# A change to a kernel

A Trainium2 kernel in raw Bass. Each change is traced through the code before it is run; then its result is given, and at the end why.

## The inputs

From the reference program:

~~~python
kernel_name = 'mk_perceiver_d4_seqx_r8_7ef273'
~~~

The reference program's inputs, by name, type and shape:

~~~text
x: float32 [64, 32, 128]
ctx_1024: float32 [64, 257, 128]
L0_xattn_W1: float32 [128, 128]
L0_xattn_b1: float32 [128]
L0_xattn_W2: float32 [128, 128]
L0_xattn_b2: float32 [128]
L0_xattn_gamma: float32 [128]
L0_xattn_beta: float32 [128]
L0_attn_A_log: float32 [128, 16]
L0_attn_D_param: float32 [128]
L0_attn_W_delta: float32 [128, 128]
L0_attn_b_delta: float32 [128]
L0_attn_W_B: float32 [128, 16]
L0_attn_W_C: float32 [128, 16]
L0_attn_W_router: float32 [128, 4]
L0_attn_Wg: float32 [4, 128, 256]
L0_attn_Wu: float32 [4, 128, 256]
L0_attn_Wd: float32 [4, 256, 128]
L0_attn_wn_exp: float32 [4, 256]
L0_attn_norm_w: float32 [128]
L0_ffn_router_w: float32 [128, 4]
L0_ffn_router_b: float32 [4]
L0_ffn_wq: float32 [4, 128, 128]
L0_ffn_bq: float32 [4, 128]
L0_ffn_wk: float32 [4, 128, 128]
L0_ffn_bk: float32 [4, 128]
L0_ffn_wv: float32 [4, 128, 128]
L0_ffn_bv: float32 [4, 128]
L0_ffn_wo: float32 [4, 128, 128]
L0_ffn_bo: float32 [4, 128]
L1_xattn_edge_index: int32 [2, 16]
L1_xattn_Wq: float32 [128, 128]
L1_xattn_bq: float32 [128]
L1_xattn_Wk: float32 [128, 128]
L1_xattn_bk: float32 [128]
L1_xattn_Wv: float32 [128, 128]
L1_xattn_bv: float32 [128]
L1_attn_w_q: float32 [128, 128]
L1_attn_w_k: float32 [128, 128]
L1_attn_w_v: float32 [128, 128]
L1_attn_w_o: float32 [128, 128]
L1_ffn_w12: float32 [8, 256, 128]
L1_ffn_w3: float32 [8, 128, 128]
L1_ffn_shared_w1: float32 [512, 128]
L1_ffn_shared_w2: float32 [512, 128]
L1_ffn_shared_w3: float32 [128, 512]
L1_ffn_router_w: float32 [8, 128]
L1_ffn_expert_bias: float32 [8]
L2_xattn_hW: float32 [128, 128]
L2_xattn_hb: float32 [128]
L2_xattn_cW: float32 [128, 128]
L2_xattn_cb: float32 [128]
L2_xattn_qW: float32 [128, 128]
L2_xattn_qb: float32 [128]
L2_xattn_kW: float32 [128, 128]
L2_xattn_kb: float32 [128]
L2_xattn_vW: float32 [128, 128]
L2_xattn_vb: float32 [128]
L2_xattn_oW: float32 [128, 128]
L2_xattn_ob: float32 [128]
L2_attn_wq: float32 [128, 128]
L2_attn_bq: float32 [128]
L2_attn_wk: float32 [128, 128]
L2_attn_bk: float32 [128]
L2_attn_wv: float32 [128, 128]
L2_attn_bv: float32 [128]
L2_attn_wo: float32 [128, 128]
L2_attn_bo: float32 [128]
L2_ffn_gate_w: float32 [16, 128]
L2_ffn_w1: float32 [16, 128, 512]
L2_ffn_w2: float32 [16, 512, 128]
L3_xattn_ln1_g: float32 [128]
L3_xattn_ln1_b: float32 [128]
L3_xattn_ln2_g: float32 [128]
L3_xattn_ln2_b: float32 [128]
L3_xattn_Wq: float32 [128, 1024]
L3_xattn_Wkv: float32 [128, 2048]
L3_xattn_Wo: float32 [1024, 128]
L3_attn_w_qkvw: float32 [128, 512]
L3_attn_w_out: float32 [128, 128]
L3_ffn_ln1_g: float32 [128]
L3_ffn_ln1_b: float32 [128]
L3_ffn_ln2_g: float32 [128]
L3_ffn_ln2_b: float32 [128]
L3_ffn_Wq: float32 [128, 128]
L3_ffn_Wk: float32 [128, 128]
L3_ffn_Wv: float32 [128, 128]
L3_ffn_Wo: float32 [128, 128]
L3_ffn_Wg: float32 [128, 8]
L3_ffn_W1: float32 [8, 128, 512]
L3_ffn_b1: float32 [8, 512]
L3_ffn_W2: float32 [8, 512, 128]
L3_ffn_b2: float32 [8, 128]
~~~

## The kernel

This version passes the check below. Parts that the changes do not touch are left out, as marked.

~~~python
from contextlib import ExitStack
import numpy as np
import concourse.bass as bass
from concourse import mybir
F32 = mybir.dt.float32
BF16 = mybir.dt.bfloat16
I32 = mybir.dt.int32
ALU = mybir.AluOpType
ACT = mybir.ActivationFunctionType
AXX = mybir.AxisListType.X
P = 128
NB, S, D = 64, 32, 128
# ... lines 13 to 17 left out
U = 257
# ... lines 19 to 21 left out
NG = H // HG
# ... lines 23 to 38 left out
KIND = {"outsq": "square", "ffn_relu": "relu", "gelu": "relu", "expA": "soft", "soft_exp": "exp", "high": "parts",
# ... lines 40 to 44 left out
        "mean": "ms", "totals": "ms", "zero": "cleared", "ones_row": "cleared", "second_dve": "second",
# ... lines 46 to 73 left out
    def due(self, *events):
        out = {}
        for event in events:
            if event is None:
                continue
            name, key = event
            if any(isinstance(k, int) and k < 0 for k in (key if isinstance(key, tuple) else (key,))):
                continue
            sem, value = ("any", 1) if self.tally.dry else self.tally.at[event]
            if value > max(self.seen.get(sem, 0), out.get(sem, 0)):
                out[sem] = value
        if self.tally.dry:
            return []
        self.seen.update(out)
        return [(self.tally.sem(sem), value) for sem, value in out.items()]
class Region:
    def __init__(self, arena, lo, hi):
        self.arena, self.lo, self.at, self.hi = arena, lo, lo, hi
# ... lines 92 to 148 left out
        self.arena = arena = stack.enter_context(nc.sbuf_tensor("arena", [P, ARENA], F32))
        self.PS = stack.enter_context(nc.psum_tensor("PS", [P, 8, 512], F32))
        keep = Region(arena, 0, 7200)
        self.X, self.XN = keep.take(NT, D), keep.take(NT, D)
# ... lines 153 to 175 left out
def norm_stats_dve(e, T, tag, q, src, eps, small, ready=None, twice=False, by_act=False, key=None):
# ... lines 177 to 204 left out
def norm_apply_dve(e, T, tag, q, dst, src, small, gamma=None, beta=None, twice=False, key=None):
# ... lines 206 to 228 left out
def norm_dve(e, T, tag, dst, src, eps, small, ready=None, gamma=None, beta=None, twice=False):
# ... lines 230 to 241 left out
def norm_pool(e, T, g, tag, small, twice=False, qs=range(NQ)):
# ... lines 243 to 246 left out
    norm_pool(e, T, g, tag, small, qs=(q,))
# ... lines 248 to 272 left out
def cols_pe(e, T, g, tag, src, free, banks, ready=None, warm=(0, 0, 0, 0), qs=range(NQ)):
# ... lines 274 to 291 left out
def cols_act(e, T, g, tag, dst, banks, by_position=False, qs=range(0, NQ, 2)):
# ... lines 293 to 297 left out
def cols_dve(e, T, g, tag, dst, banks, by_position=False, qs=range(1, NQ, 2)):
# ... lines 299 to 303 left out
def lin_pe(e, T, g, tag, w_, src, free, banks, ready, qs=range(NQ)):
# ... lines 305 to 311 left out
def lin_act(e, T, g, tag, dst, banks, bias=None, qs=range(0, NQ, 2)):
# ... lines 313 to 321 left out
def lin_dve(e, T, g, tag, dst, banks, bias=None, qs=range(1, NQ, 2)):
# ... lines 323 to 406 left out
def rows_to_x_dve(e, T, g, tag, b, q, bias=None, tmp=None):
# ... lines 408 to 428 left out
        norm_pool(e, T, self.g, self.n, self.g.small, qs=(q,))
    def start_dve(self, e, T, by_position=False):
# ... lines 431 to 437 left out
    def start_pe(self, e, T, free, fill=None):
# ... lines 439 to 443 left out
        cols_pe(e, T, g, self.n, g.XN, free, range(4), warm=warm, qs=range(NQ - 1))
        if fill is not None:
            fill()
        cols_pe(e, T, g, self.n, g.XN, free, range(4), warm=warm, qs=(NQ - 1,))
    def start_act(self, e, T, by_position=False):
# ... lines 449 to 458 left out
class CrossAttention:
# ... lines 460 to 500 left out
    def pe(self, e, T, free, ready, more, steps, idle, first=None):
# ... lines 502 to 566 left out
    def act(self, e, T, more, steps, first=None):
# ... lines 568 to 599 left out
    def dve(self, e, T, more, steps):
        tag, PS = self.tag, self.g.PS
        def maxima(i):
            st = self.st[i % 4]
            for w in T.due(("x_scores", (tag, i)), ("x_out", (tag, i - 4))):
                e.wait_ge(*w)
            e.tensor_reduce(st[:, 0:1], PS[:, i % 3, 0:U], AXX, ALU.max).then_inc(*T.step())
            for w in T.due(T.prev()):
                e.wait_ge(*w)
            if self.shift is None:
                e.tensor_scalar(st[:, 1:2], st[:, 0:1], -self.scale, None, ALU.mult).then_inc(*T.done("x_negmax", (tag, i)))
                return
            shift = self.shift[:, i:i + 1]
            e.scalar_tensor_tensor(out=st[:, 4:5], in0=st[:, 0:1], scalar=self.scale, in1=shift, op0=ALU.mult,
                                   op1=ALU.add).then_inc(*T.step())
            for w in T.due(T.prev()):
                e.wait_ge(*w)
            e.tensor_tensor(st[:, 1:2], shift, st[:, 4:5], ALU.subtract).then_inc(*T.done("x_negmax", (tag, i)))
# ... lines 618 to 630 left out
        maxima(0)
        for i in range(steps):
            if i + 1 < NT:
                maxima(i + 1)
# ... lines 635 to 690 left out
        cols_act(e, T, g, 0, g.XT, self.COLS, qs=(0,))
# ... lines 692 to 774 left out
class L0Attn(Layer):
# ... lines 776 to 778 left out
    def __init__(self, g):
# ... lines 780 to 785 left out
        self.rest = [room.take(QW) for _ in range(2)]
# ... lines 787 to 818 left out
    def pe(self, e, T):
# ... lines 820 to 841 left out
        def hidden(n, f):
# ... lines 843 to 845 left out
            for b, what, name, after in two[::-1] if f else two:
                for w in T.due(free[b], ("a0_y", q)):
                    e.wait_ge(*w)
                e.matmul(PS[:, b, :], W[what][:, at:at + P], self.yT[:, cut(q)], start=True, stop=True).then_inc(*T.done(name, (n, f)))
# ... lines 850 to 912 left out
    def act(self, e, T):
# ... lines 914 to 919 left out
        def prepare(q, k):
            c, r = cut(q), self.rest[q % 2]
# ... lines 922 to 1039 left out
    def dve(self, e, T):
# ... lines 1041 to 1045 left out
        def prepare(q, k):
            c, r = cut(q), self.rest[q % 2]
# ... lines 1048 to 1202 left out
class HeadStream:
    BANK, WIDE = 5, S + HG
    def __init__(self, g, tag, room, parts, xT, scale, OT, block=None, softcap=None):
# ... lines 1206 to 1213 left out
        self.rest = [room.take(H) for _ in range(2)]
# ... lines 1215 to 1286 left out
    def dve(self, e, T, more):
# ... lines 1288 to 1298 left out
        def divide(m):
            rest, both = self.rest[m % 2], PS[:, 7, 0:NG * self.WIDE].rearrange("p (n w) -> p n w", n=NG)
            for w in T.due(("h_average", (tag, m))):
                e.wait_ge(*w)
            e.reciprocal(rest.rearrange("p (n h) -> p n h", n=NG), both[:, :, S:]).then_inc(*T.step())
            for w in T.due(T.prev(), ("h_back", (tag, m - 2))):
                e.wait_ge(*w)
            e.tensor_tensor(self.mean[m % 2].rearrange("p (n h d) -> p n h d", n=NG, h=HG),
                            both[:, :, 0:S].rearrange("p n (h d) -> p n h d", h=HG),
                            spread(rest.rearrange("p (n h) -> p n h", n=NG), [P, NG, HG, HD], 3),
# ... lines 1309 to 1362 left out
    def pool(self, e, T, more, first=None, then=None):
# ... lines 1364 to 2072 left out
        before = None
# ... lines 2074 to 2138 left out
        before = None
# ... lines 2140 to 2274 left out
        self.before = [room.take(NT, E), room.take(NT, E)]
# ... lines 2276 to 2349 left out
        self.after.free = free
# ... lines 2351 to 2413 left out
        before, other = self.before
# ... lines 2415 to 2469 left out
class L3Cross(Layer):
# ... lines 2471 to 2514 left out
    def own(self, what, count=1):
        at = {"eps": 8, "minus": 9, "mixed": 16}[what]
# ... lines 2517 to 2968 left out
class L3Attn(Layer):
# ... lines 2970 to 2973 left out
    PASSES_AT = {0: (("first", 0), ("second", 0)), 1: (("sums", 0), ("first", 1)), 2: (("second", 1), ("sums", 1)),
# ... lines 2975 to 2979 left out
    MAXIMA_AT, TOTAL_AT, MIX_AT = {2: 0, 3: 1, 5: 2, 11: 3}, {5: 0, 7: 1, 10: 2, 14: 3}, {8: 0, 9: 1, 12: 2, 16: 3}
# ... lines 2981 to 3037 left out
    def passes_at(self, n):
        for q in range(self.LAST):
            for what, u in self.PASSES_AT.get(n - 16 * q - self.START, ()):
                yield what, self.NU * q + u
    def rest(self, table):
# ... lines 3043 to 3046 left out
    def store(self, e, T, q, half=None):
# ... lines 3048 to 3060 left out
    def fetch(self, e, T, q, half=None):
# ... lines 3062 to 3169 left out
        e.activation(self.a(U), self.a(U), ACT.Exp, scale=float(2 ** -0.5)).then_inc(*T.done("m3_exp", U))
    def step_act(self, e, T, n):
        for U in self.unit_at(n, self.EXP_AT):
# ... lines 3173 to 3178 left out
    def act(self, e, T):
# ... lines 3180 to 3182 left out
            for w in T.due(("m3_back_turned", q)):
                e.wait_ge(*w)
            e.copy(self.yT[q], PS[:, b, :]).then_inc(*T.done("m3_yT", q))
        for q in range(2):
            turned_back(q, q)
        self.apply_act(e, T, NT - 1)
        self.turned_act(e, T, NT - 1, 2)
        for k in (0, 2):
            self.features_act(e, T, self.LAST, k, 4 + k)
        for u in self.rest(self.EXP_AT):
            self.exp_act(e, T, self.unit(u))
        for u in range(self.NE):
            banks = PS[:, 4 * u:4 * u + 4, :]
            for w in T.due(("m3_less", u)):
                e.wait_ge(*w)
            e.activation(self.ex[u].rearrange("p j g -> p (j g)").rearrange("p (b n) -> p b n", b=4), banks, ACT.Exp,
                         scale=float(2 ** -0.5)).then_inc(*T.done("m3_exp", ("end", u)))
            if u == 0:
                e.activation(banks, banks, ACT.Exp, scale=float(2 ** -0.5)).then_inc(*T.done("m3_exp_again", u))
        for q in range(2, NQ):
            turned_back(q, q - 2)
    def pass_pool(self, e, T, what, U):
        NU = self.NU
        q = U // NU
        features = [("m3_z_act", (q, k)) for k in range(4)]
        a, b = self.a(U), self.b(U)
        a4, b4 = self.by_four(a), self.by_four(b)
        if what == "first":
            for w in T.due(*features, ("m3_mixed", U - 3)):
                e.wait_ge(*w)
            e.tensor_tensor(a4, spread(self.of(U, 0, 0), self.wide, 3), spread(self.of(U, 1, 0), self.wide, 2),
                            ALU.mult).then_inc(*T.done("m3_first", U))
        if what == "second":
            for w in T.due(*features, ("m3_mixed", U - 3)):
                e.wait_ge(*w)
            e.tensor_tensor(b4, spread(self.of(U, 0, 1), self.wide, 3), spread(self.of(U, 1, 1), self.wide, 2),
                            ALU.mult).then_inc(*T.done("m3_second_pool", U))
        if what == "sums":
            for w in T.due(("m3_first", U), ("m3_second_pool", U)):
                e.wait_ge(*w)
            e.tensor_tensor(a, a, b, ALU.add).then_inc(*T.done("m3_sums", U))
        if what == "less":
            x = self.least[:, U % NU, :].rearrange("p (j h) -> p j h", h=self.NP)
            for w in T.due(("m3_least", U), ("m3_sums", U)):
                e.wait_ge(*w)
            e.tensor_tensor(a4, a4, spread(x, self.wide, 3), ALU.subtract).then_inc(*T.done("m3_less_pool", U))
        if what == "weigh":
            for w in T.due(("m3_exp", U), ("m3_sums", U)):
                e.wait_ge(*w)
            e.tensor_tensor(b4, a4, spread(self.of(U, 2, 1), self.wide, 2), ALU.mult).then_inc(*T.done("m3_weighed", (U, 0)))
        if what == "weigh_more":
            for w in T.due(("m3_total", U), ("m3_weighed", (U, 0))):
                e.wait_ge(*w)
            e.tensor_tensor(a4, a4, spread(self.of(U, 2, 0), self.wide, 2), ALU.mult).then_inc(*T.done("m3_weighed", (U, 1)))
    def root_pool(self, e, T, t):
        g = self.g
        root_pool(e, T, g, g.small[:, t, 7:8], ("m3", t), ("norm_var", ("m3", t)))
        for w in T.due(("norm_root", ("m3", t))):
            e.wait_ge(*w)
        e.tensor_tensor(g.small[:, t, 1:2], g.small[:, t, 0:1], g.small[:, t, 7:8], ALU.mult).then_inc(*T.done("norm_shift", ("m3", t)))
    def step_pool(self, e, T, n):
        for what, U in self.passes_at(n):
            self.pass_pool(e, T, what, U)
        t = self.stats_at(n)
        if t is not None:
            self.root_pool(e, T, t)
    def pool(self, e, T):
        fence_before(e, T, self.n)
        features = [("m3_z_act", (self.LAST, 2)), ("m3_z_dve", (self.LAST, 3))]
        rest = [(what, self.unit(u)) for several in self.rest(self.PASSES_AT) for what, u in several]
        def products(u):
            for w in T.due(*features):
                e.wait_ge(*w)
            e.tensor_tensor(self.pa[u].rearrange("p j (h g) -> p j h g", g=self.NP), spread(self.at_end(u, 0, 0), self.wide_end, 3),
                            spread(self.at_end(u, 1, 0), self.wide_end, 2), ALU.mult).then_inc(*T.done("m3_first", ("end", u)))
        def weighed(u):
            for w in T.due(("m3_exp", ("end", u))):
                e.wait_ge(*w)
            for f in range(1 + u):
                m = e.tensor_tensor(self.by_four(self.vp[u][:, f, :]), self.ex[u].rearrange("p j (h g) -> p j h g", g=self.NP),
# ... lines 3263 to 3273 stand in the diff
        for q in range(self.LAST):
            self.after.begin_pool(e, T, q)
    def stats_dve(self, e, T, t):
        s, own = self.g.small[:, t, :], self.around.own
        for w in T.due(("k3_added", t)):
            e.wait_ge(*w)
        e.bn_stats(s[:, 0:6], self.g.X[:, t, :]).then_inc(*T.step())
        for w in T.due(T.prev()):
            e.wait_ge(*w)
        e.bn_aggr(s[:, 6:8], s[:, 0:6]).then_inc(*T.step())
        for w in T.due(T.prev()):
            e.wait_ge(*w)
        e.tensor_tensor(s[:, 0:1], own("minus"), s[:, 6:7], ALU.mult).then_inc(*T.step())
        e.tensor_tensor(s[:, 7:8], own("eps"), s[:, 7:8], ALU.add).then_inc(*T.done("norm_var", ("m3", t)))
    def maxima_dve(self, e, T, U):
        for w in T.due(("m3_sums", U), ("m3_less_pool", U - self.NU)):
            e.wait_ge(*w)
        e.tensor_reduce(self.least[:, U % self.NU, :], self.a(U).rearrange("p (r g) -> p r g", g=self.NP), AXX,
                        ALU.max).then_inc(*T.done("m3_least", U))
    def total_dve(self, e, T, U):
        total = self.total[:, U % self.NU, :]
        for w in T.due(("m3_exp", U)):
            e.wait_ge(*w)
        e.tensor_reduce(total, self.a(U).rearrange("p (r g) -> p r g", g=self.NP), AXX, ALU.add).then_inc(*T.done("m3_total", U))
    def mix_dve(self, e, T, U, sums):
# ... lines 3299 to 3304 stand in the diff
        e.tensor_reduce(sums, self.ab[U % 3].rearrange("p e (r g) -> p (e r) g", g=self.NP), AXX, ALU.add).then_inc(*T.step())
        for w in T.due(T.prev()):
            e.wait_ge(*w)
        e.tensor_tensor(mixed, mixed, spread(total, [P, 2, n], 1), ALU.mult).then_inc(*T.step())
        for w in T.due(T.prev(), (f"m3_back{q - 1}", (None, "out", 3, 1)) if q else None):
            e.wait_ge(*w)
        dst = self.o.rearrange("p h (j e) -> p e j h", e=2)[:, :, self.JU * u:self.JU * u + self.JU, :]
        for f in range(2):
            m = e.tensor_tensor(dst[:, f], mixed[:, f].rearrange("p (j h) -> p j h", h=self.NP), self.of(U, 3, f), ALU.mult)
        m.then_inc(*T.done("m3_mixed", U))
    def step_dve(self, e, T, n):
        for U in self.unit_at(n, self.MIX_AT):
            self.mix_dve(e, T, U, self.around.own("mixed", P))
        for U in self.unit_at(n, self.TOTAL_AT):
            self.total_dve(e, T, U)
        for U in self.unit_at(n, self.MAXIMA_AT):
            self.maxima_dve(e, T, U)
        t = self.stats_at(n)
        if t is not None:
            self.stats_dve(e, T, t)
    def dve(self, e, T):
        g, PS, NP, JE = self.g, self.g.PS, self.NP, self.JE
        fence_before(e, T, self.n)
        features = [("m3_z_act", (self.LAST, 2)), ("m3_z_dve", (self.LAST, 3))]
        def features_out(k):
            for w in T.due(("m3_z_out", (self.LAST, k)), ("m3_mixed", self.NU * (self.LAST - 2) + self.NU - 1)):
                e.wait_ge(*w)
            e.tensor_copy(self.z[self.LAST % 2][:, 4 * k:4 * k + 4, :], four(PS[:, 4 + k, :])).then_inc(*T.done("m3_z_dve", (self.LAST, k)))
        def products(u):
            for w in T.due(*features):
                e.wait_ge(*w)
            e.tensor_tensor(self.pb[u].rearrange("p j (h g) -> p j h g", g=NP), spread(self.at_end(u, 0, 1), self.wide_end, 3),
                            spread(self.at_end(u, 1, 1), self.wide_end, 2), ALU.mult).then_inc(*T.done("m3_second_dve", ("end", u)))
        def maxima(u):
            rows = PS[:, 4 * u:4 * u + 4, :].rearrange("p b (r g) -> p (b r) g", g=NP)
            for w in T.due(("m3_scores", u)):
                e.wait_ge(*w)
            e.tensor_reduce(self.least_end[:, u], rows, AXX, ALU.max, negate=True).then_inc(*T.done("m3_least", ("end", u)))
        def weigh(u):
            total = self.total_end[:, u]
            for w in T.due(("m3_exp", ("end", u))):
                e.wait_ge(*w)
            e.tensor_reduce(total, self.ex[u].rearrange("p j (h g) -> p (j h) g", h=NP), AXX, ALU.add).then_inc(*T.step())
            for w in T.due(T.prev()):
                e.wait_ge(*w)
            e.reciprocal(total, total).then_inc(*T.step())
            if u:
                return
            for w in T.due(("m3_exp_again", u)):
                e.wait_ge(*w)
            scores = PS[:, 4 * u:4 * u + 4, :].rearrange("p b (j h g) -> p (b j) h g", h=NP, g=NP)
            e.tensor_tensor(self.by_four(self.vp[u][:, 1, :]), scores, spread(self.at_end(u, 2, 1), self.wide_end, 2),
                            ALU.mult).then_inc(*T.step())
        def mix(u):
            total, mixed = self.total_end[:, u], PS[:, 4 * u, 0:2 * JE * NP]
            for w in T.due(("m3_weighed", ("end", u)), T.prev()):
                e.wait_ge(*w)
            e.tensor_reduce(mixed, self.vp[u].rearrange("p e (r g) -> p (e r) g", g=NP), AXX, ALU.add).then_inc(*T.step())
            mixed = mixed.rearrange("p (e r) -> p e r", e=2)
            for w in T.due(T.prev()):
                e.wait_ge(*w)
            e.tensor_tensor(mixed, mixed, spread(total, [P, 2, JE * NP], 1), ALU.mult).then_inc(*T.step())
            for w in T.due(T.prev(), (f"m3_back{self.LAST - 1}", (None, "out", 3, 1))):
                e.wait_ge(*w)
            dst = self.o.rearrange("p h (j e) -> p e j h", e=2)[:, :, JE * u:JE * u + JE, :]
            for f in range(2):
                m = e.tensor_tensor(dst[:, f], mixed[:, f].rearrange("p (j h) -> p j h", h=NP), self.at_end(u, 3, f), ALU.mult)
            m.then_inc(*T.done("m3_mixed", ("end", u)))
        def residual(q, b):
            x = self.rows_of(q)
            for w in T.due(("m3_rows", q)):
                e.wait_ge(*w)
            e.tensor_tensor(x, four(PS[:, b, :]), x, ALU.add).then_inc(*T.done("m3_added", q))
            for w in T.due(("m3_added", q)):
                e.wait_ge(*w)
            self.after.begin_dve(e, T, q)
        self.stats_dve(e, T, NT - 1)
        mixes, totals, maximas = ([self.unit(u) for u in self.rest(x)] for x in (self.MIX_AT, self.TOTAL_AT, self.MAXIMA_AT))
        self.total_dve(e, T, totals[0])
        self.maxima_dve(e, T, maximas[0])
        features_out(1)
# ... lines 3386 to 3398 stand in the diff
        mix(1)
        residual(2, 0)
        for q in range(NQ - 1):
            self.after.begin_rows_dve(e, T, q)
        residual(3, 1)
class L3Ffn(Layer):
    n, ends, E, F, K = 11, 12, 8, 512, 2
    ROW = D + 2
    TILES = (2 * NTOK - E) // P + E
    WIDTH = F + 4 * D + 4
    RING, SLOTS, LEAD = 8, 12, 5
    EARLY = NT * (D + 8)
    BANKS = (5, 5, 5), (5, 5, 5), (5, 5, 2), (3, 7, 3)
    def __init__(self, g):
        self.g = g
        E, W = self.E, g.W
        early = Region(g.arena, ARENA - self.EARLY, ARENA)
        self.small, self.hr = early.take(NT, 8), early.take(NT, D)
        room = Region(g.arena, g.MID_LO, ARENA - self.EARLY)
        self.qT, self.kT, self.OT = room.take(NTOK), room.take(NTOK), room.take(NTOK)
        self.heads = HeadStream(g, 11, room, [(self.qT, self.kT, lambda q: [lin("f3_q", q)], lambda q: [lin("f3_k", q)], W["f3_Wv"], None)],
                                g.XT, float(1.0 / np.sqrt(np.float32(HD))), self.OT)
        self.fill = room.take(NT, self.ROW)
        self.rows = [room.take(NT, self.ROW) for _ in range(2)]
        self.logits, self.probs = room.take(NT, E), room.take(NT, E)
        self.sel, self.key = [room.take(NT, E) for _ in range(2)], room.take(4, E)
        self.both = room.take(NT * E // 2).bitcast(BF16).rearrange("p (t e) -> p t e", e=E)
        self.run, self.runh = room.take(NT + 1, E), room.take(NT * E // 2).bitcast(BF16).rearrange("p (t e) -> p t e", e=E)
        self.upto, self.ones = room.take(P // 2).bitcast(BF16), room.take(P // 2).bitcast(BF16)
        self.top, self.first, self.place = [room.take(4) for _ in range(2)], room.take(4), room.take(4, E)
        self.ex, self.den, self.slotf = room.take(NT), room.take(4), room.take(4)
        self.slot = [room.take(NT).bitcast(I32) for _ in range(2)]
        self.count, self.tiles, self.end, self.skip = (room.take(1, parts=E) for _ in range(4))
        self.full, self.past = room.take(NT, parts=E), room.take(self.TILES, parts=E)
        self.listf, self.list = room.take(self.TILES, parts=1), room.take(self.TILES, parts=1).bitcast(I32)
        self.w = [room.take(self.WIDTH) for _ in range(self.RING)]
        self.x = [room.take(self.ROW) for _ in range(self.SLOTS)]
        self.xT, self.hT, self.y = [room.take(P) for _ in range(2)], [room.take(4, P) for _ in range(3)], [room.take(D) for _ in range(4)]
        self.wT = room.take(NTOK, parts=E)
        self.back = [ap.rearrange("p (t d) -> p t d", d=D) for ap in (self.qT, self.kT)]
    def begin_dve(self, e, T, q):
        norm_stats_dve(e, T, "f3_h", 0, self.g.X[:, q::NQ, :], 1e-5, self.small[:, q::NQ, :], twice=True, key=q)
    def begin_pool(self, e, T, q):
        root_pool(e, T, self.g, self.small[:, q::NQ, 0:2], ("f3_h", q), ("norm_var", ("f3_h", q)))
    def begin_rows_dve(self, e, T, q):
        W = self.g.W
        norm_apply_dve(e, T, "f3_h", 0, self.hr[:, q::NQ, :], self.g.X[:, q::NQ, :], self.small[:, q::NQ, :], W["f3_g1"], W["f3_b1"],
                       twice=True, key=q)
    def once(self, e, T, quarters):
        for q in quarters:
            for t in range(4 * q, 4 * q + 4):
                i = e.tensor_scalar(self.g.XN[:, t, :], self.g.X[:, t, :], self.small[:, t, 6:7], self.small[:, t, 0:1],
                                    ALU.subtract, ALU.mult)
            i.then_inc(*T.done("normed", (11, q)))
    def half(self, e, T):
        fence_before(e, T, self.n + 1)
    def since(self, m, n):
        x = self.heads.done(m - n)
        return x[1] if x is not None and x[1] < NQ - 1 else None
    def normed(self, q):
        return "normed", ("f3_m", q)
    def loaded(self, k):
        return f"f3_tile{k % self.SLOTS}", k
    def weighed(self, k):
        return f"f3_weights{k % self.RING}", k
    def sp(self, e, T):
        g, t, E = self.g, self.g.t, self.E
        lists = t["lists"].rearrange("(a p) w -> a p w", p=P)
        fence_before(e, T, self.n)
        for w in T.due(("f3_zero", 0)):
            e.wait_ge(*w)
        for x in range(E):
            e.dma_start(t["lists"][NTOK * x:NTOK * x + NTOK, :].rearrange("(p a) w -> p a w", p=P),
                        self.fill).then_inc(*T.done("f3_slots_in", x, 16))
        e.dma_start(lists[NT * E], self.fill[:, 0, :]).then_inc(*T.done("f3_slots_in", E, 16))
        def weights(k):
            for w in T.due(("f3_down", k - self.RING)):
                e.wait_ge(*w)
            at = e.value_load(self.list[0:1, k:k + 1], min_val=0, max_val=NT * E)
            x = g.nc.s_assert_within(at >> 4, 0, E)
# ... lines 3479 to 3544 left out
        for name, out, left, right, before in (("count", g.PS[0:E, 4, 0:1], self.run[:, NT, :], C["ones"][:, 0:1], ("f3_counts", NQ - 1)),
                                               ("end", g.PS[0:E, 4, 0:1], C["upto"][0:E, 0:E], self.tiles, ("f3_tiles", 0)),
                                               ("list", g.PS[0:1, 4, 0:self.TILES], self.skip, self.past, ("f3_past", 0))):
# ... lines 3548 to 4019 left out
~~~

## The check

Each version is built for the chip and then run in the instruction-level simulator with its race detector on. The run must end, and the outputs must be finite and agree with the reference within bounds. A version can fail by a data race, a semaphore race, a deadlock, NaN or inf, wrong values, a read of memory that it has not written, or a refusal by the build. The simulator fills memory that was never written with NaN and refuses most reads of bytes that still belong to an earlier tile.

## Change 1, to the kernel above

~~~diff
--- before.py
+++ after.py
@@ -3263,11 +3263,11 @@
                                     spread(self.at_end(u, 2, f), self.wide_end, 2), ALU.mult)
             m.then_inc(*T.done("m3_weighed", ("end", u)))
         self.root_pool(e, T, NT - 1)
-        for what, U in rest[:-2]:
+        for what, U in rest[:2]:
             self.pass_pool(e, T, what, U)
         products(0)
         products(1)
-        for what, U in rest[-2:]:
+        for what, U in rest[2:]:
             self.pass_pool(e, T, what, U)
         weighed(0)
         weighed(1)
@@ -3299,6 +3299,8 @@
         q, u = divmod(U, self.NU)
         n = self.JU * self.NP
         total, mixed = self.total[:, u, :], sums.rearrange("p (e r) -> p e r", e=2)
+        for w in T.due(("m3_total", U)):
+            e.wait_ge(*w)
         e.reciprocal(total, total).then_inc(*T.step())
         for w in T.due(("m3_weighed", (U, 1)), ("m3_mixed", U - 1)):
             e.wait_ge(*w)
@@ -3386,13 +3388,13 @@
         features_out(3)
         products(0)
         products(1)
-        self.total_dve(e, T, totals[1])
         for q in range(2):
             residual(q, q)
         self.mix_dve(e, T, mixes[0], self.mixed)
         maxima(0)
+        self.total_dve(e, T, totals[1])
+        maxima(1)
         self.mix_dve(e, T, mixes[1], self.mixed)
-        maxima(1)
         weigh(0)
         weigh(1)
         mix(0)
~~~

### Trace

1. The hunks in order.
- Pool `pool`: the split of `rest` around `products(0)` and `products(1)` moves from the last two passes to the first two. It touches `ab`, `pa`, and the events `m3_first`, `m3_weighed` and `m3_less_pool`.
- DVE `mix_dve`: a wait on `("m3_total", U)` goes in front of the reciprocal of `total`.
- DVE tail: `total_dve(totals[1])` moves from before the residuals to after `maxima(0)`. `maxima(1)` moves ahead of `mix_dve(mixes[1])`. These touch `total`, `least_end`, `self.mixed`, `o`, and PSUM banks 0-7.

2. Which units remain? The tables give `MAXIMA_AT` 11:3, `TOTAL_AT` 10:2 and 14:3, `MIX_AT` 12:2 and 16:3. The tail uses one maximum, two totals and two mixes. That fits a cut at about offset 10, with NU = 4. With LAST = 3, the last looped quarter is q=2, so the units would be U=10 and U=11, in slots 10%3=1 and 11%3=2. The definitions of `rest` and the later `PASSES_AT` entries are left out.

3. Does the Pool hunk close a cycle? `products` waits for `features`, namely `m3_z_act (LAST,2)` and `m3_z_dve (LAST,3)`. Act issues `features_act` before its loop over `self.rest(self.EXP_AT)`, so it needs no late pass. On DVE, `features_out(3)` follows `total_dve(totals[0])` and `maxima_dve(maximas[0])`.
- The total needs `m3_exp` of U=10.
- The maximum needs `m3_sums` of U=11.

Would a pass supplying either of these now stand behind `products`? Printed entries put sums of unit 0 at offset 1 and of unit 1 at 2, against maxima at 2 and 3. So sums comes one offset before its maximum, which suggests offset 10 for unit 3, the head of `rest`. The exact entries are left out; the printed lines show no pass that `features` needs after `rest[:2]`.

4. Follow the other late passes through the new order.
- `less` of 11 waits for `m3_least`, which DVE issues before the features.
- `weigh` of 10 waits for `m3_exp`, and `weigh_more` of 10 for `m3_total` of 10; both come early.
- `mix_dve(mixes[0])` needs `m3_weighed (10,1)`, which Pool reaches after `products` with no wait on that mix.
- `weigh_more` of 11 waits for `m3_total` of 11, now after `maxima(0)`. `maxima(0)` needs `m3_scores 0`, whose products Pool has already issued.

No cycle appears here. Pool then takes `weighed(0)`, which waits for the end exponentials.

5. Does `maxima(1)` before `mix_dve(mixes[1])` deadlock? It needs `m3_scores 1`, fed by `products(1)` on both engines, issued earlier. The mix of 11 needs `m3_weighed (11,1)`, which needs the moved total; that total is issued before both `maxima(1)` and the mix. PE's order is left out, but no printed wait makes scores 1 depend on `m3_mixed` of 11. Residual 2, which needs the completed quarter, still stands after `mix(1)`.

6. Does moving the total break its data? It reads `a(11)` after `m3_exp`. Pool's overwrite in `weigh_more` waits for `m3_total`, so the write-after-read is ordered. The next reader is the reciprocal in `mix_dve`. Only `maxima(1)` stands between, and the Trainium skill's VectorE page says that the pipeline drain does not make a same-engine read-after-write safe. The added `T.due(("m3_total", U))` wait closes this. The event is given by `T.done("m3_total", U)`, and each total precedes its mix both in `step_dve` over time and in the tail.

7. Can `self.mixed` or `o` be overwritten early? The second mix still waits for `("m3_mixed", U - 1)` before its reduce. Its multiplies wait for `T.prev()`. The new neighbour `maxima(1)` writes only `least_end[:, 1]`. `weigh(0)` waits for `m3_exp ("end", 0)` as before, and its reciprocal waits for `T.prev()`.

8. Does PSUM collide? `maxima(1)` reads banks 4-7 only after `m3_scores 1`. Act's exponential for u=1 waits for `m3_less 1`; the PE lines for that are left out. No new reader of these banks is added, only an earlier one behind its own wait.

9. Does `pa` overlap live slots now that Pool writes it earlier? The layout is left out. `pa` may only be compared with `pb`, which DVE already writes before either tail mix; no printed line shows an overlap of `pa` with slots 1 or 2. Operands and shapes do not change, so legality and space stay.

10. Weighing: the riskiest access is the reciprocal of a total freshly reduced on the same engine, closed by the new `m3_total` wait. The remaining doubt is a deadlock if `sums` of the last unit falls outside `rest[:2]`, or an unseen overlap of `pa`. The printed lines favour a run that ends with right values; the forecast is a pass.

Verdict before the run: it passes the check (chance of passing: 73 in 100).

### Result

The version passed the check.

## Why change 1 passed

A near version failed with a data race:

~~~text
RaceCondition: Single-core race (core 0)
READ(arena) without proper synchronization with prior op WRITE(arena) which is DVE instruction #3106, but this READ is only synchronized with DVE instructions through #3105.
Prior Instruction I-20263 : DVE TensorReduce wait:S[s_act_exp]>=419 out=[dt.float32@arena_set+20968:[[53200, 128], [1, 64]]] in=[dt.float32@arena_set+44305:[[53200, 128], [16, 64], [1, 16]]] op=AluOpType.add axis=AxisListType.X  update:S[s_dve_least]++1
Current Instruction I-20266 : DVE Reciprocal out=[dt.float32@arena_set+20968:[[53200, 128], [1, 64]]] in=[dt.float32@arena_set+20968:[[53200, 128], [1, 64]]]  update:S[s_dve_dve_step]++1
~~~

From that version to this one:

~~~diff
--- before.py
+++ after.py
@@ -3300,4 +3300,6 @@
         n = self.JU * self.NP
         total, mixed = self.total[:, u, :], sums.rearrange("p (e r) -> p e r", e=2)
+        for w in T.due(("m3_total", U)):
+            e.wait_ge(*w)
         e.reciprocal(total, total).then_inc(*T.step())
         for w in T.due(("m3_weighed", (U, 1)), ("m3_mixed", U - 1)):
~~~

The place most easily broken is the read of `total` at the head of `mix_dve`. `total_dve` writes that slice with a `tensor_reduce` on DVE, and `e.reciprocal(total, total)` reads it on the same engine. In the earlier order `self.total_dve(e, T, totals[1])` stood before both residuals and the first mix, whose waits on later DVE events came before the second mix. After the change only `maxima(1)` separates the moved total from its mix by issue, and it waits on `m3_scores`, not on the total.

The added `for w in T.due(("m3_total", U)):` closes this. The near version lacks just those two lines. Its message names the reduce I-20263, DVE instruction #3106, writing `arena_set+20968`, and the Reciprocal I-20266 reading the same address, which carries no wait and is synchronized only through #3105. That I-20263 is the moved total of the second tail unit is likely; the message gives no unit number.

The deciding rule is that same-engine order does not make a read-after-write safe. The race detector enforces it, as the message shows, and the VectorE skill page says the DRAIN does not provide it; that page also measured one intervening DVE op removing the staleness, so harm on the chip in the near version is unclear (not run).

The trace in hindsight. The forecast was right. Step 6 decided it: the reciprocal of a freshly reduced total, closed by the `m3_total` wait, which the near version's race confirms.

Steps 2 and 3 inferred the remaining units and the head of `rest` from table entries partly left out ("which suggests offset 10 for unit 3"). Steps 5 and 8 rested on PE lines left out, and step 9 on an unprinted layout.

The pass settles for the simulator that this order neither deadlocks nor races, so the doubts about `sums` and `pa` are closed there.

To carry over. When a DVE reduction is moved closer to the DVE instruction that reads its result, check that the reader still waits, directly or through an earlier wait, on that reduction's completion.
